# A change to a kernel

A Trainium2 kernel in raw Bass. Each change is traced through the code before it is run; then its result is given, and at the end why.

## The inputs

From the reference program:

~~~python
kernel_name = 'mk_audio_tower_d2_tok_audfeat2048_r4_93aef8'
~~~

The reference program's inputs, by name, type and shape:

~~~text
x: float32 [16, 750, 512]
L0_attn_W_dt_in: float32 [64, 512]
L0_attn_W_dt_out: float32 [512, 64]
L0_attn_b_dt_out: float32 [512]
L0_attn_W_B: float32 [16, 512]
L0_attn_W_C: float32 [16, 512]
L0_attn_D: float32 [512]
L0_attn_A_log: float32 [512, 16]
L0_ffn_w_gate: float32 [2048, 512]
L0_ffn_w_up: float32 [2048, 512]
L0_ffn_w_down: float32 [512, 2048]
L1_attn_W_in: float32 [512, 1536]
L1_attn_b_in: float32 [1536]
L1_attn_W_out: float32 [512, 512]
L1_attn_b_out: float32 [512]
L1_attn_gamma: float32 [512]
L1_attn_beta: float32 [512]
L1_ffn_W1: float32 [2048, 512]
L1_ffn_W2: float32 [512, 2048]
~~~

## The kernel

This version passes the check below. Parts that the changes do not touch are left out, as marked.

~~~python
import math
import numpy as np
import concourse.bass as bass
from concourse import mybir
from contextlib import ExitStack
def audio_tower(nc, x, w_dt_in, w_dt_out, b_dt_out, w_b, w_c, d_skip, a_log,
                w_gate, w_up, w_down, w_in, b_in, w_out, b_out, gamma, beta,
                w1, w2, rot_cos, rot_sin, out):
    fp32, bf16, i32 = mybir.dt.float32, mybir.dt.bfloat16, mybir.dt.int32
    fp8 = mybir.dt.float8e4
    ALU = mybir.AluOpType
    ACT = mybir.ActivationFunctionType
    AX = mybir.AxisListType.X
    BATCH, C3, D = x.shape
    SEQ = C3 // 3
    PAIRS = BATCH // 2
    TK = SEQ // 2
    NT = 4
    TOK = NT * TK
    P = 128
    KC = D // P
# ... lines 22 to 24 left out
    FF = w_gate.shape[0]
    FC = FF // P
# ... lines 27 to 38 stand in the diff
    ctx = ExitStack()
    with ctx:
        def sb(name, shape, dt=fp32):
            return ctx.enter_context(nc.sbuf_tensor(name, shape, dt))
        def sem(name):
            return ctx.enter_context(nc.semaphore(name))
        gate8 = sb("gate8", [P, KC, FF], fp8)
        up8 = sb("up8", [P, KC, FF], fp8)
        down8 = sb("down8", [P, FC, D], fp8)
        win = sb("win", [P, KC, 3 * D])
# ... lines 49 to 64 left out
        magic = sb("magic", [P, 1])
        wsum = sb("wsum", [P, 12])
        wmean = sb("wmean", [P, 3])
        wscale = sb("wscale", [P, 3])
# ... lines 69 to 75 stand in the diff
        lg = e[:, 1, 0:TOK]
        nmx = sb("nmx", [P, KC])
# ... lines 78 to 83 left out
        decay = sb("decay", [P, NA, GN, TOK])
        sx = sb("sx", [P, NBUF, GN, TOK])
        bb = sb("bb", [P, 2, GN, TOK])
        cb = sb("cb", [P, 2, GN, TOK])
        hB = sb("hB", [TK, NT, D])
        Z = sb("Z", [P, 4, D])
        X = sb("X", [P, 4, D])
        M = sb("M", [P, 2048])
        N = sb("N", [P, 2048])
        zB = Z[0:TK]
        pbuf = [Z[0:TK].rearrange("p a b -> p (a b)"), N[0:TK, :]]
# ... lines 95 to 97 left out
        zq = pq.rearrange("p (a b) -> p a b", a=NT)
# ... lines 99 to 103 left out
        w1s = [M[:, n * D:(n + 1) * D] for n in range(2)]
        w2s = [M[:, (2 + n) * D:(3 + n) * D] for n in range(2)]
        prod = Z[0:TK]
        yT = Z[:, :, 0:TOK]
        hq = [Z[:, n, 0:TOK] for n in range(4)]
        ob = X[0:TK]
        stT = sb("stT", [TK, 2, 6]); mvT = sb("mvT", [TK, 2, 2]); rT = sb("rT", [TK, 4, 2])
        stB = sb("stB", [TK, NT, 6]); mvB = sb("mvB", [TK, NT, 2]); rB = sb("rB", [TK, 4, 8])
# ... lines 112 to 117 stand in the diff
        small_in = sem("small_in")
        wload = [sem(f"wload{n}") for n in range(2)]
# ... lines 120 to 128 left out
        h_dve, h_sp, h_st, h_free = sem("h_dve"), sem("h_sp"), sem("h_stored"), sem("h_free")
# ... lines 130 to 136 left out
        b_pool, b_free = sem("b_pool"), sem("b_free")
        y_pe, y_ps, y_free = sem("y_pe"), sem("y_ps"), sem("y_free")
# ... lines 139 to 145 stand in the diff
        nn_dve, rot_dve, rn_pe = sem("nn_dve"), sem("rot_dve"), sem("rn_pe")
        a_ps, q_ps, o_ps = sem("a_ps"), sem("q_ps"), sem("o_ps")
# ... lines 148 to 150 left out
        w2_in = [sem(f"w2_in{n}") for n in range(2)]
        w1_free = [sem(f"w1_free{n}") for n in range(2)]
# ... lines 153 to 238 stand in the diff
            for j in range(NT):
                tail += ([("OUT", j)] if b else []) + ([("Y", j)] if s else [])
            return head + body + tail
        def walk(eng, emit, at):
            def rnd(t, s, b, w=None):
                at["t"], at["s"], at["b"] = t, s, b
                for step in order(t is not None, s is not None, b is not None, w):
                    if step[0] in emit:
                        emit[step[0]](*step[1:])
            rnd(0, None, None, 0)
            rnd(1, 0, None, 1)
            with eng.Fori(0, PAIRS - 2) as i:
                rnd(i + 2, i + 1, i)
            rnd(None, PAIRS - 1, PAIRS - 2)
            rnd(None, None, PAIRS - 1)
        def one(ap, i):
            return ap[bass.ds(i, 1)]
# ... lines 256 to 262 stand in the diff
            sp.sem_inc(bc_free[1], 1)
            for n in range(2):
# ... lines 265 to 280 left out
            with nc.allow_non_contiguous_dma(reason="small columns, once"):
                for dst, src in loads:
                    sp.dma_start(dst, src).then_inc(small_in, 16)
# ... lines 284 to 301 left out
            def w_lookup(f):
# ... lines 303 to 308 left out
                if f == FC - 1:
                    w_store(f)
            def t_in(n):
                src = one(x.rearrange("(i b) (g p) n -> i b p g n", b=2, p=TK), at["t"])[:, n]
                sp.dma_start(qkv[0:TK, :, :], src.rearrange("a p g n -> (a p) g n")).then_inc(x_in, 16)
            def t_st(n):
# ... lines 315 to 321 stand in the diff
            def f_bc():
                sp.wait_ge(bc_sp, 1)
                sp.sem_inc(bc_sp, -1)
                sp.dma_start(one(bc_dram, at["s"]).rearrange("a r n -> (a r) n"), proj[RANK:PJ, :]).then_inc(bc_st, 16)
                sp.wait_ge(bc_st, 16)
                sp.sem_inc(bc_st, -16)
            def s_bc(g):
                sp.wait_ge(bc_free[g % 2], 1)
                sp.sem_inc(bc_free[g % 2], -1)
                for dst, r0 in ((bb, GN * g), (cb, NS + GN * g)):
# ... lines 332 to 334 left out
            def load_hb():
                sp.wait_ge(n_free, 1)
                sp.sem_inc(n_free, -1)
                sp.dma_start(N[0:TK, :].rearrange("p (a b) -> p a b", a=NT), one(h_dram, at["s"]).rearrange("a t p n -> p (a t) n")).then_inc(hb_in, 16)
            def stream_w1(f):
# ... lines 340 to 344 left out
                sp.dma_start(w1s[f % 2], wt_dram[f][:, 0:D]).then_inc(w1_in[f % 2], 16)
            def stream_w2(f):
# ... lines 347 to 351 left out
                sp.dma_start(w2s[f % 2], wt_dram[f][:, D:2 * D]).then_inc(w2_in[f % 2], 16)
            def store_out(j):
                sp.wait_ge(out_sp, 1)
                sp.sem_inc(out_sp, -1)
                dst = one(out.rearrange("(i b) (t p) n -> i (b t) p n", b=2, p=TK), at["b"])[:, j]
                sp.dma_start(dst.rearrange("a p n -> (a p) n"), ob[:, j, :]).then_inc(out_st, 16)
# ... lines 358 to 361 left out
        def _(pe):
            at = {}
# ... lines 364 to 405 left out
            def t_v(n):
                pe.wait_ge(x_in, 16)
                pe.sem_inc(x_in, -16)
                for half in range(2):
                    pe.wait_ge(bank_free[half], 1)
                    pe.sem_inc(bank_free[half], -1)
                    for c in range(2):
                        for k in range(2):
                            sc = 2 * half + c
# ... lines 415 to 417 left out
            def t_s(n, c):
# ... lines 419 to 423 left out
            def t_e(n, c):
# ... lines 425 to 460 left out
            def f_d(c):
# ... lines 462 to 477 left out
            def a_t(j):
                pe.wait_ge(zq_pe, 1)
                pe.sem_inc(zq_pe, -1)
# ... lines 481 to 485 left out
            def gate_up(j, c):
# ... lines 487 to 506 left out
            def down(j):
# ... lines 508 to 522 left out
            def key_value(j):
# ... lines 524 to 573 left out
            def ff_down(f):
# ... lines 575 to 584 left out
                last.then_inc(yf_ps if f == FC - 1 else w2_free[f % 2], 1)
# ... lines 586 to 589 left out
        def _(act):
            at = {}
            A = nc.scalar.activation
            def self_done(n=1):
                act.wait_ge(act_link, n)
                act.sem_inc(act_link, -n)
            act.sem_inc(b_free, NBUF)
            act.sem_inc(a_free, NA)
            act.wait_ge(small_in, 16 * 16)
            act.sem_inc(small_in, -(16 * 16))
            A(acoef[:, :, :], acoef[:, :, :], ACT.Exp).then_inc(act_link, 1)
# ... lines 601 to 604 left out
            A(wproj[:, :, :], bank[0][:, :].rearrange("p (c n) -> p c n", c=KC)[:, :, 0:PJ], ACT.Copy).then_inc(bank_free[0], 1)
            A(wdt[:, :], bank[1][0:RANK, :], ACT.Copy).then_inc(bank_free[1], 1)
            A(acoef[:, :, :], acoef[:, :, :], ACT.Copy, scale=-1.0).then_inc(act_link, 1)
            self_done()
            act.sem_inc(setup_sp, 1)
            def w_ternary(n):
                m, q = n // 4, n % 4
                for g in range(4):
# ... lines 613 to 615 left out
                    dst = down8[:, 4 * g:4 * g + 4, q * P:(q + 1) * P]
                    if m < 2:
                        dst = (gate8, up8)[m][:, :, (4 * q + g) * P:(4 * q + g + 1) * P]
                    A(dst, src, ACT.Copy, saturate=False).then_inc(bank_free[2 + g], 1)
                act.sem_inc(tern_free, 1)
            def w_lookup(f):
# ... lines 622 to 624 left out
                for half in range(2):
                    act.wait_ge(wt_ps, 1)
                    act.sem_inc(wt_ps, -1)
                    A(M[:, 1024 * (f % 2) + half * D:1024 * (f % 2) + (half + 1) * D], bank[2 + 2 * (f % 2) + half][:, :], ACT.Copy)\
                        .then_inc(act_link, 1)
                act.wait_ge(act_link, 2)
                act.sem_inc(act_link, -2)
# ... lines 632 to 638 left out
            def t_v(n):
                for half in range(2):
                    act.wait_ge(vt_ps, 1)
                    act.sem_inc(vt_ps, -1)
                    A(vT[:, 2 * half:2 * half + 2, :].rearrange("p a n -> p (a n)"), bank[half][:, 0:TOK], ACT.Copy)\
                        .then_inc(bank_free[half], 1)
            def t_s(n, c):
                act.wait_ge(mx_act, 1)
                act.sem_inc(mx_act, -1)
                A(e[:, c, :], bank[c % 2][:, :], ACT.Exp, bias=nms[:, c:c + 1], scale=SOFT_SCALE,
                  accum_out=rsum[:, c:c + 1]).then_inc(e_exp, 1)
            def t_e(n, c):
                if c % 2 == 0:
                    act.wait_ge(et_ps_a, 1)
# ... lines 653 to 664 stand in the diff
                A(u[:, c, :], bank[c % 2][:, 0:TOK], ACT.Copy).then_inc(bank_free[c % 2], 1)
            def f_p():
# ... lines 667 to 669 left out
                A(proj, bank[0][0:PJ, 0:TOK], ACT.Copy).then_inc(bank_free[0], 1)
            def f_d(c):
# ... lines 672 to 676 left out
                A(lg, bank[b][:, 0:TOK], ACT.Abs, bias=bdt[:, c:c + 1]).then_inc(act_link, 1)
                self_done()
                act.sem_inc(bank_free[b], 1)
                A(lg, lg, ACT.Exp, scale=-1.0).then_inc(act_link, 1)
                self_done()
                A(lg, lg, ACT.Ln, bias=1.0).then_inc(lg_dve, 1)
# ... lines 683 to 694 left out
            def a_t(j):
# ... lines 696 to 701 left out
                A(xq[:, :, j * TK:(j + 1) * TK], src, ACT.Copy).then_inc(bank_free[6 + j % 2], 1)
            def square(j, c):
                act.wait_ge(p_act, 1)
                act.sem_inc(p_act, -1)
                act.sem_inc(bank_free[2 + 2 * (c % 2)], 1)
                act.sem_inc(bank_free[3 + 2 * (c % 2)], 1)
                if c > 0:
                    act.wait_ge(square_done, 1)
                    act.sem_inc(square_done, -1)
                A(junk[:, :], pbuf[j % 2][:, c * D:(c + 1) * D], ACT.Square, accum_out=ss[:, j % 2, c:c + 1])\
                    .then_inc(square_done, 1)
            def gate_up(j, c):
                act.wait_ge(g_ps, 1)
                act.sem_inc(g_ps, -1)
                A(pbuf[j % 2][:, c * D:(c + 1) * D], bank[2 + 2 * (c % 2)][0:TK, :], ACT.Silu, scale=cB[:, 2, j:j + 1])\
                    .then_inc(g_dve, 1)
                if c > 0:
                    square(j, c - 1)
            def gate_up_last(j):
# ... lines 721 to 733 stand in the diff
                    act.sem_inc(pt_ps, -1)
                    src = bankb[6 + half].rearrange("p (k n) -> p k n", n=P)[:, :, 0:TK]
                    A(pT[:, 8 * half:8 * half + 8, 0:TK], src, ACT.Copy).then_inc(bank_free[6 + half], 1)
            def x_t(c, which):
                act.wait_ge(xt_ps, 1)
                act.sem_inc(xt_ps, -1)
                if which == 1:
                    A(xT[:, c, :], bank[6 + c % 2][:, 0:TOK], ACT.Identity, scale=gcol[:, c:c + 1], bias=bcol[:, c:c + 1])\
                        .then_inc(bank_free[6 + c % 2], 1)
                else:
                    A(xT[:, c, :], bank[6 + c % 2][:, 0:TOK], ACT.Copy).then_inc(bank_free[6 + c % 2], 1)
            def key_value(j):
                act.wait_ge(kv_act, 1)
                act.sem_inc(kv_act, -1)
                for o in range(2):
                    A(junk[:, :], kv[j % 2][:, o, :], ACT.Square, accum_out=n2[:, o, j:j + 1]).then_inc(act_link, 1)
                    self_done()
                act.sem_inc(nn_dve, 1)
            def ff_up(f):
# ... lines 753 to 755 left out
                A(hq[f % 4], bank[6 + f % 2][:, 0:TOK], ACT.Identity, scale=10.0, bias=magic[:, :]).then_inc(hq_dve, 1)
            def ff_down(f):
                act.wait_ge(gl_act, 1)
                act.sem_inc(gl_act, -1)
                A(hq[f % 4], hq[f % 4], ACT.Gelu_apprx_tanh, scale=float(np.float32(0.1))).then_inc(af_pe, 1)
            walk(act, {"T_v": t_v, "T_s": t_s, "T_e": t_e, "T_h": t_h, "F_z": f_z, "F_p": f_p, "F_d": f_d, "E": decays,
                       "A_t": a_t, "G": gate_up, "Gl": gate_up_last, "Qb": quant,
                       "Qc": quant_out, "X_t": x_t, "KV": key_value, "H": ff_up, "Y2": ff_down, "WT": w_ternary,
                       "WL": w_lookup}, at)
        @block.vector
        def _(dve):
            at = {}
            V = nc.vector
            def link(ins):
# ... lines 770 to 782 stand in the diff
                link(V.tensor_reduce(wsum[:, n:n + 1], (Z, X)[n % 2][:, :, :].rearrange("p a b -> p (a b)"), AX, ALU.add,
                                     apply_absolute_value=True))
                dve.sem_inc(wfree[n % 2], 1)
            def w_means():
# ... lines 787 to 789 left out
                link(V.tensor_reduce(wmean[:, :], bank[2][:, 0:12].rearrange("p (a b) -> p a b", b=4), AX, ALU.add))
                dve.sem_inc(bank_free[2], 1)
                link(V.tensor_scalar(wmean[:, :], wmean[:, :], 1.0 / (FF * D), 1e-5, ALU.mult, ALU.max))
                link(V.reciprocal(wscale[:, :], wmean[:, :]))
            def w_ternary(n):
# ... lines 795 to 803 left out
                V.tensor_scalar(tern, src, wscale[:, m:m + 1], 0.5, ALU.mult, ALU.is_gt).then_inc(dve_link, 1)
                V.tensor_scalar(neg, src, wscale[:, m:m + 1], -0.5, ALU.mult, ALU.is_lt).then_inc(dve_link, 1)
# ... lines 806 to 814 left out
            def t_s(n, c):
# ... lines 816 to 818 left out
                V.tensor_scalar(nms[:, c:c + 1], nmx[:, c:c + 1], -SOFT_SCALE, None, ALU.mult).then_inc(mx_act, 1)
            def t_n(n, c):
                dve.wait_ge(e_exp, 1)
                dve.sem_inc(e_exp, -1)
                link(V.reciprocal(rinv[:, c:c + 1], rsum[:, c:c + 1]))
                V.tensor_scalar(e[:, c, :], e[:, c, :], rinv[:, c:c + 1], None, ALU.mult).then_inc(bank_free[c % 2], 1)
            def t_e(n, c):
# ... lines 826 to 828 left out
                    V.tensor_copy(eT[:, c, :], bank[1][:, :]).then_inc(bank_free[1], 1)
# ... lines 830 to 839 stand in the diff
                    V.bn_aggr(mvT[:, j, :], stT[:, j, :]).then_inc(dve_link, 1)
# ... lines 841 to 854 stand in the diff
                V.tensor_scalar(dt[:, c, :], bank[(c + 1) % 2][:, 0:TOK], bdt[:, c:c + 1], 0.0, ALU.add, ALU.max)\
# ... lines 856 to 858 left out
                link(V.tensor_tensor(dt[:, c, :], dt[:, c, :], lg, ALU.add))
# ... lines 860 to 862 left out
                link(V.tensor_tensor(u[:, c, :], u[:, c, :], dt[:, c, :], ALU.mult))
# ... lines 864 to 873 left out
            def scan(n):
# ... lines 875 to 889 left out
                V.tensor_tensor(sx[:, n % NBUF], sx[:, n % NBUF], cb[:, g % 2], ALU.mult).then_inc(b_pool, 1)
            def y_add(j):
# ... lines 892 to 900 left out
            def stats():
                for j in range(NT):
                    V.bn_stats(stB[:, j, :], hB[:, j, :]).then_inc(dve_link, 1)
                dve.wait_ge(dve_link, NT)
                dve.sem_inc(dve_link, -NT)
                for j in range(NT):
                    V.bn_aggr(mvB[:, j, :], stB[:, j, :]).then_inc(dve_link, 1)
                dve.wait_ge(dve_link, NT)
                dve.sem_inc(dve_link, -NT)
            def centre(rcol):
                for j in range(NT):
                    V.tensor_scalar(zB[:, j, :], hB[:, j, :], mvB[:, j, 0:1], rB[:, 1, rcol + j:rcol + j + 1],
                                    ALU.subtract, ALU.mult).then_inc(dve_link, 1)
                dve.wait_ge(dve_link, NT)
                dve.sem_inc(dve_link, -NT)
# ... lines 916 to 942 stand in the diff
                dve.wait_ge(u_ps, 1)
# ... lines 944 to 964 stand in the diff
                    dve.sem_inc(q_dve, -1)
                    sl = slice(half * 1024, (half + 1) * 1024)
                    V.tensor_scalar(pq[:, sl], pbuf[j % 2][:, sl], MAGIC, None, ALU.subtract).then_inc(pq_pe, 1)
# ... lines 968 to 973 stand in the diff
                stats()
                V.tensor_scalar(rB[:, 0, 0:NT], mvB[:, :, 1], 1.0 + 1e-5, 1e-10, ALU.mult, ALU.add).then_inc(dve_link, 1)
# ... lines 976 to 982 stand in the diff
                V.scalar_tensor_tensor(cB[:, 6, :], mvB[:, :, 0], -1.0, rB[:, 1, NT:2 * NT], ALU.mult, ALU.mult).then_inc(dve_link, 1)
                dve.wait_ge(dve_link, 2)
                dve.sem_inc(dve_link, -2)
                for j in range(NT):
                    V.tensor_scalar(hB[:, j, :], hB[:, j, :], cB[:, 5, j:j + 1], cB[:, 6, j:j + 1], ALU.mult, ALU.add)\
                        .then_inc(hb_pool, 1)
            def key_value(j):
# ... lines 990 to 1001 left out
            def key_times_value(j):
                h = D // 2
                V.tensor_tensor(prod[:, j, h:D], kv[j % 2][:, 0, h:D], kv[j % 2][:, 1, h:D], ALU.mult).then_inc(dve_link, 1)
                dve.wait_ge(rot_dve, 1)
                dve.sem_inc(rot_dve, -1)
                V.tensor_tensor(prod[:, j, 0:h], rot[j % 2][:, 0, :], rot[j % 2][:, 1, :], ALU.mult).then_inc(dve_link, 1)
                dve.wait_ge(dve_link, 2)
                dve.sem_inc(dve_link, -2)
                dve.wait_ge(nn_dve, 1)
# ... lines 1011 to 1017 stand in the diff
                dve.wait_ge(a_ps, 1)
                dve.sem_inc(a_ps, -1)
                link(V.tensor_reduce(acol[:, :, :], bank[6][:, 0:4 * KC].rearrange("p (b k t) -> p b k t", b=2, k=KC), AX, ALU.add))
                dve.sem_inc(bank_free[6], 1)
                link(V.tensor_scalar(acol[:, :, :], acol[:, :, :], 0.5, 0.5, ALU.mult, ALU.add))
            def q_t(c):
                dve.wait_ge(q_ps, 1)
                dve.sem_inc(q_ps, -1)
                for b in range(2):
                    V.tensor_scalar(yT[:, c, b * SEQ:(b + 1) * SEQ], bank[2 + c][:, b * SEQ:(b + 1) * SEQ], bq[:, c:c + 1],
                                    acol[:, b, c:c + 1], ALU.add, ALU.mult).then_inc(dve_link, 1)
# ... lines 1029 to 1031 left out
            def attn_out(j):
# ... lines 1033 to 1036 left out
                link(V.tensor_tensor(hB[:, j, :], bank[2 + j][0:TK, :], hB[:, j, :], ALU.add))
                dve.sem_inc(bank_free[2 + j], 1)
# ... lines 1039 to 1045 stand in the diff
                dve.wait_ge(hq_dve, 1)
                dve.sem_inc(hq_dve, -1)
                dve.sem_inc(bank_free[6 + f % 2], 1)
                link(V.tensor_scalar(hq[f % 4], hq[f % 4], MAGIC - 32768.0, MAGIC + 32767.0, ALU.max, ALU.min))
                V.tensor_scalar(hq[f % 4], hq[f % 4], MAGIC, None, ALU.subtract).then_inc(gl_act, 1)
            def final(j):
# ... lines 1052 to 1054 left out
                    dve.sem_inc(w2_free[1], 1)
# ... lines 1056 to 1063 stand in the diff
            at = {}
            G = nc.gpsimd
            def link(ins):
                ins.then_inc(pool_link, 1)
                pool.wait_ge(pool_link, 1)
                pool.sem_inc(pool_link, -1)
            pool.sem_inc(y_free, 1)
            link(G.memset(ident[:, :], 0.0))
            link(G.affine_select(out=ident[:, :], in_=ident[:, :], compare_op=ALU.not_equal, fill=1.0, base=0,
# ... lines 1073 to 1078 left out
            def y_start():
# ... lines 1080 to 1083 left out
                for c in range(KC):
                    G.tensor_scalar(yacc[:, c, :], u[:, c, :], dcol[:, c:c + 1], None, ALU.mult).then_inc(pool_link, 1)
                pool.wait_ge(pool_link, KC)
                pool.sem_inc(pool_link, -KC)
                pool.sem_inc(y0_dve, 1)
            def reduce_states(n):
# ... lines 1090 to 1099 left out
            def add_bout():
# ... lines 1101 to 1105 left out
            def rotary(j):
# ... lines 1107 to 1111 left out
                pair = kv[j % 2][:, :, 0:D // 2].rearrange("p a (n two) -> p a n two", two=2)
                ro = rot[j % 2].rearrange("p a (n two) -> p a n two", two=2)
                x1, x2 = pair[:, :, :, 0], pair[:, :, :, 1]
                for first, second, op, o in ((x1, x2, ALU.subtract, 0), (x2, x1, ALU.add, 1)):
                    G.tensor_tensor(rt1, first, cs, ALU.mult).then_inc(pool_link, 1)
                    G.tensor_tensor(rt2, second, sn, ALU.mult).then_inc(pool_link, 1)
                    pool.wait_ge(pool_link, 2)
# ... lines 1119 to 1125 stand in the diff
def kernel(**inputs):
    import numpy as _np
# ... lines 1128 to 1132 left out
    for name in _INS:
        a = _np.ascontiguousarray(inputs[name])
        arrays[f"in_{name}"] = a
        args.append(nc.dram_tensor(f"in_{name}", a.shape, _mybir.dt.from_np(a.dtype), kind="ExternalInput").ap())
# ... lines 1137 to 1139 left out
    for name, a in (("rot_cos", _np.cos(ang)), ("rot_sin", _np.sin(ang))):
        a = a.astype(_np.float32)
        arrays[name] = a
        args.append(nc.dram_tensor(name, a.shape, _mybir.dt.float32, kind="ExternalInput").ap())
    shape = (inputs["x"].shape[0], seq, inputs["x"].shape[2])
    args.append(nc.dram_tensor("out_0", shape, _mybir.dt.float32, kind="ExternalOutput").ap())
# ... lines 1146 to 1148 left out
~~~

## The check

Each version is built for the chip and then run in the instruction-level simulator with its race detector on. The run must end, and the outputs must be finite and agree with the reference within bounds. A version can fail by a data race, a semaphore race, a deadlock, NaN or inf, wrong values, a read of memory that it has not written, or a refusal by the build. The simulator fills memory that was never written with NaN and refuses most reads of bytes that still belong to an earlier tile.

## Change 1, to the kernel above

~~~diff
--- before.py
+++ after.py
@@ -27,12 +27,13 @@
     GN = 2
     GROUPS = NS // GN
     STEPS = GROUPS * KC
-    NA, NBUF = 3, 2
+    NA, NBUF = 4, 2
     AHEAD = 3
     MAGIC = 12582912.0
     SOFT_SCALE = 1.0 / math.sqrt(SEQ)
     RSQRT_SEED = 1597463007.0
-    PACE = (0.5, 0.5, 0.5)
+    AT_G, AT_X, AT_KV = (0.1, 0.2), (1, 3), (1, 1)
+    AT_Q, AT_O, AT_H, AT_Y = (1.5, 1), (1.5, 1), (0.5, 0.2), (0.5, 0.2)
     h_dram = nc.dram_tensor("h_scratch", [PAIRS, NT, TK, D], fp32, kind="Internal").ap()
     bc_dram = nc.dram_tensor("bc_scratch", [PAIRS, 2 * NS, TOK], fp32, kind="Internal").ap()
     wt_dram = nc.dram_tensor("ffn_weights_scratch", [FC, P, 2 * D], fp32, kind="Internal").ap()
@@ -69,7 +70,6 @@
         qkv = sb("qkv", [P, 6, D])
         e = sb("e", [P, KC, D])
         vT = sb("vT", [P, KC, SEQ])
-        h_sb = sb("h_sb", [TK, 2, D])
         z = sb("z", [TK, NT, D])
         eT = qkv[:, 0:4, :]
         proj = e[0:PJ, 0, 0:TOK]
@@ -112,6 +112,7 @@
         cB = sb("cB", [TK, 8, NT])
         pc = sb("pc", [TK, 8, 4]); ss = sb("ss", [TK, 2, 4]); n2 = sb("n2", [TK, 2, NT])
         acol = sb("acol", [P, 2, KC])
+        pm = sb("pm", [TK, 4]); sc = sb("sc", [TK, 8, 4])
         junk = sb("junk", [TK, D], bf16)
         bank = [ctx.enter_context(nc.psum_tensor(f"bank{n}", [P, 512], fp32)) for n in range(8)]
         bankb = [b[:, :].bitcast(bf16) for b in bank]
@@ -139,7 +140,8 @@
         hb_in = sem("hb_in")
         zq_pe, xq_ps = sem("zq_pe"), sem("xq_ps")
         g_ps, u_ps, g_dve, p_act = sem("g_ps"), sem("u_ps"), sem("g_dve"), sem("p_act")
-        ss_dve, k_act, q_dve = sem("ss_dve"), sem("k_act"), sem("q_dve")
+        ss_pool, m_pool, c4_dve = sem("ss_pool"), sem("m_pool"), sem("c4_dve")
+        k_act, q_dve, p_dve, pm_dve = sem("k_act"), sem("q_dve"), sem("p_dve"), sem("pm_dve")
         pq_pe, pt_ps, d_ps = sem("pq_pe"), sem("pt_ps"), sem("d_ps")
         z1_pe, xt_ps, hb_pool, hb_dve = sem("z1_pe"), sem("xt_ps"), sem("hb_pool"), sem("hb_dve")
         kv_ps, kv_act, kv_pool = sem("kv_ps"), sem("kv_act"), sem("kv_pool")
@@ -153,86 +155,87 @@
         w2_free = [sem(f"w2_free{n}") for n in range(2)]
         hf_ps, hq_dve, gl_act, af_pe, yf_ps = sem("hf_ps"), sem("hq_dve"), sem("gl_act"), sem("af_pe"), sem("yf_ps")
         out_sp, out_st = sem("out_sp"), sem("out_stored")
-        dve_link, act_link, pool_link = sem("dve_link"), sem("act_link"), sem("pool_link")
+        dve_link, dve_side, act_link, pool_link = sem("dve_link"), sem("dve_side"), sem("act_link"), sem("pool_link")
         mul_b_done, scan_done, square_done = sem("mul_b_done"), sem("scan_done"), sem("square_done")
         bank_free = [sem(f"bank_free{n}") for n in range(8)]
         block = ctx.enter_context(nc.Block())
-        def merge(*streams):
-            keyed = []
+        def merge(spine, *streams):
+            res, at_, got = [], [0] * len(streams), [0.0] * len(streams)
+            for step, *shares in spine:
+                res.append(step)
+                for n, stream in enumerate(streams):
+                    total = sum(w for _, w in stream)
+                    share = sum(row[1 + n] for row in spine)
+                    got[n] += shares[n] / share * total
+                    while at_[n] < len(stream) and got[n] >= stream[at_[n]][1] - 1e-9:
+                        got[n] -= stream[at_[n]][1]
+                        res.append(stream[at_[n]][0])
+                        at_[n] += 1
             for n, stream in enumerate(streams):
-                total, at_ = sum(w for _, w in stream), 0.0
-                for k, (step, w) in enumerate(stream):
-                    keyed.append(((at_ + PACE[n] * w) / max(total, 1e-9), n, k, step))
-                    at_ += w
-            return [step for *_, step in sorted(keyed)]
+                res += [step for step, _ in stream[at_[n]:]]
+            return res
         def steps_t():
             out_ = []
             for n in range(2):
                 out_ += [(("T_in", n), 1), (("T_v", n), 3), (("T_s", n, 0), 2), (("T_s", n, 1), 2), (("T_n", n, 0), 2),
                          (("T_s", n, 2), 2), (("T_n", n, 1), 2), (("T_s", n, 3), 2), (("T_n", n, 2), 2), (("T_n", n, 3), 2)]
-                out_ += [(("T_e", n, c), 2) for c in range(4)] + [(("T_h", n, 0), 4), (("T_h", n, 1), 4), (("T_ln", n), 4), (("T_st", n), 1)]
+                out_ += [(("T_e", n, c), 2) for c in range(4)] + [(("T_h", n, 0), 4), (("T_h", n, 1), 4), (("T_ln", n), 4), (("T_st", n), 1), (("T_c", n), 3)]
             return out_
         def steps_b():
             out_ = []
             for j in range(NT + 2):
                 if j < NT:
-                    out_ += [(("G", j, 0), 2)]
+                    out_ += [(("G", j, 0), *AT_G)]
                 if j > 1:
-                    out_ += [(("Dn", j - 2), 3)]
+                    out_ += [(("Dn", j - 2), *AT_G)]
+                if j < NT:
+                    out_ += [(("G", j, 1), *AT_G)]
                 if 0 < j <= NT:
-                    out_ += [(("Qa", j - 1), 3)]
+                    out_ += [(("Qb", j - 1), *AT_G)]
                 if j < NT:
-                    out_ += [(("G", j, 1), 2)]
+                    out_ += [(("G", j, 2), *AT_G), (("G", j, 3), *AT_G), (("Gl", j), 0, 0)]
                 if 0 < j <= NT:
-                    out_ += [(("Qb", j - 1), 2)]
-                if j < NT:
-                    out_ += [(("G", j, 2), 2), (("G", j, 3), 2), (("Gl", j), 0.5)]
-                if 0 < j <= NT:
-                    out_ += [(("Qp", j - 1), 2), (("Qc", j - 1), 1)]
-            out_ += [(("X1",), 8)] + [(("X_t", c, 1), 1) for c in range(KC)]
+                    out_ += [(("Qp", j - 1), *AT_G), (("Qc", j - 1), *AT_G)]
+            out_ += [(("X1",), *AT_X)] + [(("X_t", c, 1), 0, 0) for c in range(KC)]
             for j in range(NT + 1):
                 if j < NT:
-                    out_ += [(("KV", j), 7)]
+                    out_ += [(("KV", j), *AT_KV)]
                 if j > 0:
-                    out_ += [(("KP", j - 1), 1)]
-            out_ += [(("Qt", c), 3.5) for c in range(KC)]
-            out_ += [(("A1",), 4)]
-            out_ += [(("W1", 0), 0), (("W2", 0), 0), (("W1", 1), 0), (("W2", 1), 0), (("HB",), 0)]
-            out_ += [(("Qv", c), 1) for c in range(KC)] + [(("O", j), 3.5) for j in range(NT)]
-            out_ += [(("X2",), 8)] + [(("X_t", c, 2), 1) for c in range(KC)]
+                    out_ += [(("KP", j - 1), 0, 0)]
+            out_ += [(("Qt", c), *AT_Q) for c in range(KC)]
+            out_ += [(("A1",), *AT_X)]
+            out_ += [(("W1", 0), 0, 0), (("W2", 0), 0, 0), (("W1", 1), 0, 0), (("W2", 1), 0, 0), (("HB",), 0, 0)]
+            out_ += [(("Qv", c), 0, 0) for c in range(KC)] + [(("O", j), *AT_O) for j in range(NT)]
+            out_ += [(("X2",), *AT_X)] + [(("X_t", c, 2), 0, 0) for c in range(KC)]
             for f in range(-AHEAD, FC):
                 g = f + AHEAD
                 if g < FC:
-                    out_ += [(("H", g), 3.4)]
+                    out_ += [(("H", g), *AT_H)]
                     if g + 2 < FC:
-                        out_ += [(("W1", g + 2), 0)]
+                        out_ += [(("W1", g + 2), 0, 0)]
                 if f >= 0:
-                    out_ += [(("Y2", f), 3.4)]
+                    out_ += [(("Y2", f), *AT_Y)]
                     if f + 2 < FC:
-                        out_ += [(("W2", f + 2), 0)]
+                        out_ += [(("W2", f + 2), 0, 0)]
             return out_
         def steps_s():
-            out_ = [(("BC", 0), 0), (("E", 0), 0), (("E", 1), 0)]
+            out_ = [(("BC", 0), 0)] + [(("E", k), 0) for k in range(2)]
             for n in range(STEPS):
                 if n % KC == 0 and n // KC + 1 < GROUPS:
                     out_ += [(("BC", n // KC + 1), 0)]
                 if n % 2 == 0:
-                    out_ += [(("E", k), 0) for k in (n + 2, ) if k < STEPS]
-                    out_ += [(("SC", n), 1)]
-                    out_ += [(("E", k), 0) for k in (n + 3, ) if k < STEPS]
-                else:
-                    out_ += [(("SC", n), 1)]
+                    out_ += [(("E", k), 0) for k in (n + 2, n + 3) if k < STEPS]
+                out_ += [(("SC", n), 1)]
             return out_
         def steps_w(part):
             if part == 0:
-                return [(("WM", n), 1) for n in range(12)] + [(("WS",), 1)]
-            return [(("WT", n), 4) for n in range(12)] + [(("WL", f), 2) for f in range(FC)]
+                return [(("WM", n), 1, 1) for n in range(12)] + [(("WS",), 1, 1)]
+            return [(("WT", n), 4, 4) for n in range(12)] + [(("WL", f), 2, 2) for f in range(FC)]
         def order(t, s, b, w=None):
             head = [("F_z", 0), ("F_z", 1), ("A_l1",), ("F_z", 2), ("F_z", 3), ("F_p",), ("A_l2",), ("F_d", 0), ("F_bc",),
                     ("F_d", 1), ("A_l3",), ("F_d", 2), ("F_d", 3)] + [("A_t", j) for j in range(NT)]
             head = [step for step in head if (s if step[0][0] == "F" else b)]
-            body = merge(steps_s() if s else [], steps_t() if t else [],
-                         steps_b() if b else steps_w(w) if w is not None else [])
+            body = merge(steps_b() if b else steps_w(w), steps_s() if s else [], steps_t() if t else [])
             if not s:
                 body = [step for step in body if step[0] != "HB"]
             tail = [] if b or not s else [("HB",)]
@@ -256,7 +259,6 @@
         @block.sync
         def _(sp):
             at = {}
-            sp.sem_inc(h_free, 1)
             sp.sem_inc(wfree[0], 1)
             sp.sem_inc(wfree[1], 1)
             sp.sem_inc(bc_free[0], 1)
@@ -315,7 +317,7 @@
                 sp.wait_ge(h_sp, 1)
                 sp.sem_inc(h_sp, -1)
                 dst = one(h_dram, at["t"])[:, 2 * n:2 * n + 2].rearrange("a t p n -> p (a t) n")
-                sp.dma_start(dst, h_sb[:, :, :]).then_inc(h_st, 16)
+                sp.dma_start(dst, z[:, 2 * n:2 * n + 2, :]).then_inc(h_st, 16)
                 sp.wait_ge(h_st, 16)
                 sp.sem_inc(h_st, -16)
                 sp.sem_inc(h_free, 1)
@@ -653,12 +655,9 @@
                     act.sem_inc(et_ps_a, -1)
                     A(eT[:, c, :], bank[0][:, :], ACT.Copy).then_inc(bank_free[0], 1)
             def t_h(n, c):
-                if c == 0:
-                    act.wait_ge(h_free, 1)
-                    act.sem_inc(h_free, -1)
                 act.wait_ge(h_ps, 1)
                 act.sem_inc(h_ps, -1)
-                A(h_sb[:, c, :], bank[c][0:TK, :], ACT.Copy).then_inc(h_dve, 1)
+                A(z[:, 2 * n + c, :], bank[c][0:TK, :], ACT.Copy).then_inc(h_dve, 1)
             def f_z(c):
                 act.wait_ge(zt_ps, 1)
                 act.sem_inc(zt_ps, -1)
@@ -721,13 +720,13 @@
                 square(j, 3)
                 act.wait_ge(square_done, 1)
                 act.sem_inc(square_done, -1)
-                act.sem_inc(ss_dve, 1)
+                act.sem_inc(ss_pool, 1)
             def quant(j):
                 act.wait_ge(k_act, 1)
                 act.sem_inc(k_act, -1)
                 for half in range(2):
                     v = pbuf[j % 2][:, half * 1024:(half + 1) * 1024]
-                    A(v, v, ACT.Identity, scale=pc[:, 5, 0:1], bias=magic[0:TK, :]).then_inc(q_dve, 1)
+                    A(v, v, ACT.Identity, scale=pc[:, 5, j:j + 1], bias=magic[0:TK, :]).then_inc(q_dve, 1)
             def quant_out(j):
                 for half in range(2):
                     act.wait_ge(pt_ps, 1)
@@ -770,13 +769,20 @@
                 ins.then_inc(dve_link, 1)
                 dve.wait_ge(dve_link, 1)
                 dve.sem_inc(dve_link, -1)
-            def rsqrt(w, y, t, n):
-                link(V.tensor_scalar(t.bitcast(i32), w.bitcast(i32), 1, None, ALU.logical_shift_right))
-                link(V.tensor_scalar(y.bitcast(i32), t.bitcast(i32), -1.0, RSQRT_SEED, ALU.mult, ALU.add))
+            def rsqrt(w, y, t, between=()):
+                between = list(between)
+                def step(ins):
+                    ins.then_inc(dve_link, 1)
+                    if between:
+                        between.pop(0)()
+                    dve.wait_ge(dve_link, 1)
+                    dve.sem_inc(dve_link, -1)
+                step(V.tensor_scalar(y.bitcast(i32), w.bitcast(i32), -0.5, RSQRT_SEED, ALU.mult, ALU.add))
                 for _ in range(3):
-                    link(V.scalar_tensor_tensor(t, y, -0.5, y, ALU.mult, ALU.mult))
-                    link(V.tensor_tensor(t, t, w, ALU.mult))
-                    link(V.scalar_tensor_tensor(y, t, 1.5, y, ALU.add, ALU.mult))
+                    step(V.scalar_tensor_tensor(t, y, -0.5, y, ALU.mult, ALU.mult))
+                    step(V.tensor_tensor(t, t, w, ALU.mult))
+                    step(V.scalar_tensor_tensor(y, t, 1.5, y, ALU.add, ALU.mult))
+                assert not between
             def w_abs(n):
                 dve.wait_ge(wload[n % 2], 16)
                 dve.sem_inc(wload[n % 2], -16)
@@ -830,10 +836,11 @@
             def t_ln(n):
                 dve.wait_ge(h_dve, 2)
                 dve.sem_inc(h_dve, -2)
+                dve.sem_inc(h_sp, 1)
                 dve.sem_inc(bank_free[0], 1)
                 dve.sem_inc(bank_free[1], 1)
                 for j in range(2):
-                    V.bn_stats(stT[:, j, :], h_sb[:, j, :]).then_inc(dve_link, 1)
+                    V.bn_stats(stT[:, j, :], z[:, 2 * n + j, :]).then_inc(dve_link, 1)
                 dve.wait_ge(dve_link, 2)
                 dve.sem_inc(dve_link, -2)
                 for j in range(2):
@@ -841,14 +848,16 @@
                 dve.wait_ge(dve_link, 2)
                 dve.sem_inc(dve_link, -2)
                 link(V.tensor_scalar(rT[:, 0, :], mvT[:, :, 1], 1e-5, None, ALU.add))
-                rsqrt(rT[:, 0, :], rT[:, 1, :], rT[:, 2, :], 2)
+                rsqrt(rT[:, 0, :], rT[:, 1, :], rT[:, 2, :])
+            def t_c(n):
+                dve.wait_ge(h_free, 1)
+                dve.sem_inc(h_free, -1)
                 for j in range(2):
-                    V.tensor_scalar(z[:, 2 * n + j, :], h_sb[:, j, :], mvT[:, j, 0:1], rT[:, 1, j:j + 1],
+                    V.tensor_scalar(z[:, 2 * n + j, :], z[:, 2 * n + j, :], mvT[:, j, 0:1], rT[:, 1, j:j + 1],
                                     ALU.subtract, ALU.mult).then_inc(dve_link, 1)
                 dve.wait_ge(dve_link, 2)
                 dve.sem_inc(dve_link, -2)
                 dve.sem_inc(z_pe, 1)
-                dve.sem_inc(h_sp, 1)
             def f_d(c):
                 dve.wait_ge(dt_ps, 1)
                 dve.sem_inc(dt_ps, -1)
@@ -916,27 +925,31 @@
             def ln_1():
                 stats()
                 link(V.tensor_scalar(rB[:, 0, 0:NT], mvB[:, :, 1], 1.0 + 1e-6, 1e-11, ALU.mult, ALU.add))
-                rsqrt(rB[:, 0, 0:NT], rB[:, 1, 0:NT], rB[:, 2, 0:NT], NT)
+                def centred(j):
+                    V.tensor_scalar(zB[:, j, :], hB[:, j, :], mvB[:, j, 0:1], None, ALU.subtract).then_inc(dve_side, 1)
+                def largest(j):
+                    dve.wait_ge(dve_side, j + 1)
+                    V.tensor_reduce(cB[:, 0, j:j + 1], zB[:, j, :], AX, ALU.max, apply_absolute_value=True).then_inc(dve_side, 1)
+                rsqrt(rB[:, 0, 0:NT], rB[:, 1, 0:NT], rB[:, 2, 0:NT],
+                      [lambda j=j: centred(j) for j in range(NT)] + [lambda j=j: largest(j) for j in range(NT)])
+                dve.wait_ge(dve_side, 2 * NT)
+                dve.sem_inc(dve_side, -2 * NT)
             def ln_2():
-                centre(0)
-                for j in range(NT):
-                    V.tensor_reduce(cB[:, 0, j:j + 1], zB[:, j, :], AX, ALU.max, apply_absolute_value=True).then_inc(dve_link, 1)
-                dve.wait_ge(dve_link, NT)
-                dve.sem_inc(dve_link, -NT)
-            def ln_3():
-                link(V.tensor_scalar(cB[:, 0, :], cB[:, 0, :], 1e-5, None, ALU.max))
-                link(V.reciprocal(cB[:, 1, :], cB[:, 0, :]))
-                V.tensor_scalar(cB[:, 2, :], cB[:, 0, :], 1.0 / 127.0, wmean[0:TK, 0:1], ALU.mult, ALU.mult).then_inc(dve_link, 1)
-                V.tensor_scalar(cB[:, 3, :], cB[:, 0, :], 1.0 / 127.0, wmean[0:TK, 1:2], ALU.mult, ALU.mult).then_inc(dve_link, 1)
-                V.tensor_scalar(cB[:, 1, :], cB[:, 1, :], 127.0, None, ALU.mult).then_inc(dve_link, 1)
+                link(V.tensor_tensor(cB[:, 0, :], cB[:, 0, :], rB[:, 1, 0:NT], ALU.mult))
+                link(V.tensor_scalar(cB[:, 0, :], cB[:, 0, :], 1e-5, 1.0 / 127.0, ALU.max, ALU.mult))
+                V.reciprocal(cB[:, 1, :], cB[:, 0, :]).then_inc(dve_link, 1)
+                V.tensor_scalar(cB[:, 2, :], cB[:, 0, :], wmean[0:TK, 0:1], None, ALU.mult).then_inc(dve_link, 1)
+                V.tensor_scalar(cB[:, 3, :], cB[:, 0, :], wmean[0:TK, 1:2], None, ALU.mult).then_inc(dve_link, 1)
                 dve.wait_ge(dve_link, 3)
                 dve.sem_inc(dve_link, -3)
+                link(V.tensor_tensor(cB[:, 1, :], cB[:, 1, :], rB[:, 1, 0:NT], ALU.mult))
+            def ln_3():
                 for j in range(NT):
                     V.tensor_scalar(zB[:, j, :], zB[:, j, :], cB[:, 1, j:j + 1], MAGIC, ALU.mult, ALU.add).then_inc(dve_link, 1)
-                dve.wait_ge(dve_link, NT)
+                for j in range(NT):
+                    dve.wait_ge(dve_link, j + 1)
+                    V.tensor_scalar(zq[:, j, :], zB[:, j, :], MAGIC, None, ALU.subtract).then_inc(zq_pe, 1)
                 dve.sem_inc(dve_link, -NT)
-                for j in range(NT):
-                    V.tensor_scalar(zq[:, j, :], zB[:, j, :], MAGIC, None, ALU.subtract).then_inc(zq_pe, 1)
             def gate_up(j, c):
                 dve.wait_ge(g_dve, 1)
                 dve.sem_inc(g_dve, -1)
@@ -944,21 +957,24 @@
                 dve.sem_inc(u_ps, -1)
                 v = pbuf[j % 2][:, c * D:(c + 1) * D]
                 V.scalar_tensor_tensor(v, bank[3 + 2 * (c % 2)][0:TK, :], cB[:, 3, j:j + 1], v, ALU.mult, ALU.mult)\
-                    .then_inc(p_act, 1)
+                    .then_inc(p_dve, 1)
+                if c > 0:
+                    largest_p(j, c - 1)
+                dve.wait_ge(p_dve, c + 1)
+                dve.sem_inc(p_act, 1)
+            def largest_p(j, c):
+                V.tensor_reduce(pm[:, c:c + 1], pbuf[j % 2][:, c * D:(c + 1) * D], AX, ALU.max, apply_absolute_value=True)\
+                    .then_inc(pm_dve, 1)
             def quant_scale(j):
-                dve.wait_ge(ss_dve, 1)
-                dve.sem_inc(ss_dve, -1)
-                V.tensor_reduce(pc[:, 0, 0:1], pbuf[j % 2], AX, ALU.max, apply_absolute_value=True).then_inc(dve_link, 1)
-                V.tensor_reduce(pc[:, 1, 0:1], ss[:, j % 2, :], AX, ALU.add).then_inc(dve_link, 1)
-                dve.wait_ge(dve_link, 2)
-                dve.sem_inc(dve_link, -2)
-                link(V.tensor_scalar(pc[:, 1, 0:1], pc[:, 1, 0:1], 1.0 / FF, 1e-6, ALU.mult, ALU.add))
-                rsqrt(pc[:, 1, 0:1], pc[:, 2, 0:1], pc[:, 3, 0:1], 1)
-                link(V.tensor_scalar(pc[:, 4, 0:1], pc[:, 0, 0:1], pc[:, 2, 0:1], 1e-5, ALU.mult, ALU.max))
-                link(V.reciprocal(pc[:, 5, 0:1], pc[:, 4, 0:1]))
-                link(V.tensor_scalar(pc[:, 5, 0:1], pc[:, 5, 0:1], 127.0, pc[:, 2, 0:1], ALU.mult, ALU.mult))
+                dve.sem_inc(p_dve, -4)
+                largest_p(j, 3)
+                dve.wait_ge(pm_dve, 4)
+                dve.sem_inc(pm_dve, -4)
+                link(V.tensor_reduce(pc[:, 0, j:j + 1], pm[:, :], AX, ALU.max))
+                dve.sem_inc(m_pool, 1)
+                link(V.tensor_scalar(pc[:, 5, j:j + 1], pc[:, 0, j:j + 1], 1e-8, 1.0 / 127.0, ALU.max, ALU.mult))
+                link(V.reciprocal(pc[:, 5, j:j + 1], pc[:, 5, j:j + 1]))
                 dve.sem_inc(k_act, 1)
-                link(V.tensor_scalar(cB[:, 4, j:j + 1], pc[:, 4, 0:1], 1.0 / 127.0, wmean[0:TK, 2:3], ALU.mult, ALU.mult))
             def quant(j):
                 for half in range(2):
                     dve.wait_ge(q_dve, 1)
@@ -968,6 +984,8 @@
             def down(j):
                 dve.wait_ge(d_ps, 1)
                 dve.sem_inc(d_ps, -1)
+                dve.wait_ge(c4_dve, 1)
+                dve.sem_inc(c4_dve, -1)
                 link(V.scalar_tensor_tensor(hB[:, j, :], bank[6][0:TK, :], cB[:, 4, j:j + 1], hB[:, j, :], ALU.mult, ALU.add))
                 dve.sem_inc(bank_free[6], 1)
             def x1():
@@ -976,7 +994,7 @@
                 V.tensor_scalar(rB[:, 0, NT:2 * NT], mvB[:, :, 1], 1e-5, None, ALU.add).then_inc(dve_link, 1)
                 dve.wait_ge(dve_link, 2)
                 dve.sem_inc(dve_link, -2)
-                rsqrt(rB[:, 0, :], rB[:, 1, :], rB[:, 2, :], 2 * NT)
+                rsqrt(rB[:, 0, :], rB[:, 1, :], rB[:, 2, :])
                 centre(0)
                 dve.sem_inc(z1_pe, 1)
                 V.tensor_scalar(cB[:, 5, :], rB[:, 1, NT:2 * NT], 1.0, None, ALU.add).then_inc(dve_link, 1)
@@ -1011,7 +1029,7 @@
                 dve.sem_inc(nn_dve, -1)
             def col_sums():
                 link(V.tensor_tensor(n2[:, 1, :], n2[:, 0, :], n2[:, 1, :], ALU.mult))
-                rsqrt(n2[:, 1, :], n2[:, 0, :], cB[:, 7, :], NT)
+                rsqrt(n2[:, 1, :], n2[:, 0, :], cB[:, 7, :])
                 dve.sem_inc(rn_pe, 1)
                 dve.sem_inc(m_free, 4)
                 dve.sem_inc(n_free, 1)
@@ -1039,7 +1057,7 @@
             def x2():
                 stats()
                 link(V.tensor_scalar(rB[:, 0, 0:NT], mvB[:, :, 1], 1e-5, None, ALU.add))
-                rsqrt(rB[:, 0, 0:NT], rB[:, 1, 0:NT], rB[:, 2, 0:NT], NT)
+                rsqrt(rB[:, 0, 0:NT], rB[:, 1, 0:NT], rB[:, 2, 0:NT])
                 centre(0)
                 dve.sem_inc(z1_pe, 1)
             def ff_up(f):
@@ -1056,8 +1074,8 @@
                 link(V.tensor_tensor(ob[:, j, :], bank[2 + j][0:TK, :], hB[:, j, :], ALU.add))
                 dve.sem_inc(bank_free[2 + j], 1)
                 dve.sem_inc(out_sp, 1)
-            walk(dve, {"T_s": t_s, "T_n": t_n, "T_e": t_e, "T_ln": t_ln, "F_d": f_d, "SC": scan, "Y": y_add,
-                       "A_l1": ln_1, "A_l2": ln_2, "A_l3": ln_3, "G": gate_up, "Qa": quant_scale, "Qb": quant, "Dn": down, "X1": x1, "KV": key_value,
+            walk(dve, {"T_s": t_s, "T_n": t_n, "T_e": t_e, "T_ln": t_ln, "T_c": t_c, "F_d": f_d, "SC": scan, "Y": y_add,
+                       "A_l1": ln_1, "A_l2": ln_2, "A_l3": ln_3, "G": gate_up, "Gl": quant_scale, "Qb": quant, "Dn": down, "X1": x1, "KV": key_value,
                        "KP": key_times_value, "A1": col_sums, "WM": w_abs, "WS": w_means, "WT": w_ternary, "Qv": q_t, "O": attn_out, "X2": x2, "H": ff_up, "OUT": final}, at)
         @block.gpsimd
         def _(pool):
@@ -1119,7 +1137,24 @@
                     pool.sem_inc(pool_link, -2)
                     link(G.tensor_tensor(ro[:, :, :, o], rt1, rt2, op))
                 pool.sem_inc(rot_dve, 1)
-            walk(pool, {"F_p": y_start, "SC": reduce_states, "X1": add_bout, "KV": rotary}, at)
+            def token_scale(j):
+                w, y, t, v = (sc[:, r, j:j + 1] for r in range(4))
+                pool.wait_ge(ss_pool, 1)
+                pool.sem_inc(ss_pool, -1)
+                link(G.tensor_tensor(sc[:, 4, 0:2], ss[:, j % 2, 0:2], ss[:, j % 2, 2:4], ALU.add))
+                link(G.tensor_tensor(w, sc[:, 4, 0:1], sc[:, 4, 1:2], ALU.add))
+                link(G.tensor_scalar(w, w, 1.0 / FF, 1e-6, ALU.mult, ALU.add))
+                link(G.tensor_scalar(y.bitcast(i32), w.bitcast(i32), -0.5, RSQRT_SEED, ALU.mult, ALU.add))
+                for _ in range(3):
+                    link(G.tensor_scalar(t, y, y, w, ALU.mult, ALU.mult))
+                    link(G.tensor_scalar(t, t, -0.5, 1.5, ALU.mult, ALU.add))
+                    link(G.tensor_tensor(y, y, t, ALU.mult))
+                pool.wait_ge(m_pool, 1)
+                pool.sem_inc(m_pool, -1)
+                link(G.tensor_scalar(v, y, pc[:, 0, j:j + 1], 1e-5, ALU.mult, ALU.max))
+                link(G.tensor_scalar(cB[:, 4, j:j + 1], v, 1.0 / 127.0, wmean[0:TK, 2:3], ALU.mult, ALU.mult))
+                pool.sem_inc(c4_dve, 1)
+            walk(pool, {"Gl": token_scale, "F_p": y_start, "SC": reduce_states, "X1": add_bout, "KV": rotary}, at)
 _INS = ["x", "L0_attn_W_dt_in", "L0_attn_W_dt_out", "L0_attn_b_dt_out", "L0_attn_W_B", "L0_attn_W_C", "L0_attn_D",
         "L0_attn_A_log", "L0_ffn_w_gate", "L0_ffn_w_up", "L0_ffn_w_down", "L1_attn_W_in", "L1_attn_b_in",
         "L1_attn_W_out", "L1_attn_b_out", "L1_attn_gamma", "L1_attn_beta", "L1_ffn_W1", "L1_ffn_W2"]
~~~

### Trace

1. Hunks in order.
- Constants: `NA` goes from 3 to 4, and the `AT_*` tuples replace `PACE`.
- `h_sb` is removed, `pm` and `sc` are added.
- Semaphores `ss_pool, m_pool, c4_dve, p_dve, pm_dve, dve_side` are new.
- `merge` is rewritten around a spine. `T_c` is added, `Qa` is dropped, and the E order changes.
- SP: the initial `h_free` increment goes, and `T_st` reads `z`.
- ACT: `t_h` writes `z`, `Gl` increments `ss_pool`, and quant reads `pc[:, 5, j:j+1]`.
- DVE: new `rsqrt`, `t_ln`/`t_c`, `ln_1` to `ln_3`, `largest_p`, `quant_scale`, and a `c4_dve` wait in `down`.
- Pool: `token_scale` reads `ss` and `pc`, and writes `sc` and `cB[:, 4]`.

2. Space. `decay` grows by GN*TOK*4 = 8*TOK bytes, at most 4096, because TOK columns fit a 512-column bank. `h_sb` returned 2*D*4 = 4096 bytes, with D = 512 from the bank-wide copies. `pm` and `sc` add 16 + 128 bytes. The total cannot be formed from the printed lines, and net growth is tiny at worst.

3. Does the decay ring overflow or deadlock? E0 and E1 come first, then E2 and E3 before SC0: four slots, NA = 4. At n = 2, E4 and E5 reuse slots 0 and 1, freed by SC0 and SC1. In the middle, E(n+3) needs SC(n-1), which precedes it. At the end, `if k < STEPS` stops the list. The exact release stands in left-out scan lines, but the distance fits.

4. Can `z` be overwritten while the store or PE reads it? `t_h` waits `h_ps`, and DVE waits `h_dve` 2 before `dve.sem_inc(h_sp, 1)`. SP waits `h_st` 16 and then increments `h_free`; `t_c` waits `h_free` 1 before writing in place. PE reads the previous pair's z in F_z, earlier than its T_h matmuls, and matmuls complete in order, so `h_ps` covers that. With the initial increment gone, `h_free` runs 0, 1, 0 per half. T_st stands before T_c in the list, so there is no cycle. The second half's `h_dve` increments need banks 0 and 1, released after the -2.

5. `rsqrt` takes ten steps (1 + 9), and `ln_1` supplies eight callbacks, so the assert holds. Callbacks 1 to 4 centre and 5 to 8 reduce. `largest(0)` waits `dve_side` 1 and `largest(3)` waits 4, and DVE increments arrive in FIFO order. The final wait is 8, then -8. A_l1 and A_l2 are adjacent on DVE, so writing Z in `ln_1` moves it past no other DVE step. The seed is w*-0.5+SEED on int32 views, as the shift form gave to within rounding.

6. Values. absmax(centred)*rstd is clamped at 1e-5 and divided by 127. Its reciprocal times rstd is the same factor as before. `pc[:, 5]` is 127/max(m, 1e-8), mathematically the old value except for tiny m. The -0.5*y*y*w + 1.5 iteration on Pool is the same Newton step. Pool operands are all SBUF, and both scalars are fp32 [P, 1].

7. `p_dve`: waits are 1 to 4 within one j, then -4. `pm_dve` waits 4, then -4. The `pm` reduction is linked before `largest_p(j+1, 0)` overwrites column 0. `k_act` follows all four maxima, so ACT's in-place quantising cannot pass their reads.

8. `cB[:, 4, j]`: Pool writes it, links, increments `c4_dve`, and `down(j)` waits. `pc[:, 0, j]` has a column per j and `m_pool` orders its read. `m_pool` and `ss_pool` may reach 2, but each has one in-order producer and one consumer.

9. `ss` has only two rows, `ss[:, j % 2, :]`. Pool reads row 0 in `G.tensor_tensor(sc[:, 4, 0:2], ss[:, j % 2, 0:2], ...)` for j = 0. ACT writes row 0 again at j = 2, through `accum_out=ss[:, j % 2, c:c + 1]`. What makes ACT wait for Pool? The only return from `token_scale` is `c4_dve`, waited in DVE `down(0)`.

10. The order in iteration 2 is G(2,0), Dn(0), G(2,1). ACT issues square(2,0) inside its `gate_up(2, 1)`. It waits `g_ps` for (2,1), and `p_act` for (2,0). DVE raises that `p_act` in `gate_up(2, 0)`, before it reaches `down(0)` and the `c4_dve` wait. PE's `g_ps` comes from G(2,1). Its wait lines are left out, but the visible releases of banks 4 and 5 in the gate steps come from ACT's `square`. So square(2,0) does not depend on `down(0)`; square(2,1) does, by the next `p_act`.

11. Could an interleaved step close it? For T, the share sum is 33.8 and the weight 88, so each G-type step adds 0.52. T_s(0,0) (cumulative 6) comes out after spine step 12, G(2,0), still before Dn(0). The next, at 8, comes at step 16, after G(2,1). For the scan, the share sum is 38.2; if STEPS is 32 (NS is not printed), SC(0) also comes after step 12 and SC(1) near step 24. Pool returns `b_free`, but the NBUF = 2 credits are back before a round's `token_scale(0)`, so DVE SC(0) needs nothing that Pool issues from `token_scale(0)` on. Nothing lies between Dn(0) and G(2,1).

12. The old code had DVE read `ss` in Qa(0), before its own later `p_act` increments, which did order it. Moving the read to Pool removes that edge. At j = 3, square(3,0) against `token_scale(1)` has the same shape: Dn(1) follows G(3,0). Pool normally reads long before, but time is not an ordering. The Trainium skill's "Architecture — The Big Picture" says engines run in parallel and synchronise only through semaphores.

13. Remaining places. `ln_3` waits `dve_link` j+1 over four in-order increments, then -4. `merge` with an empty stream adds zero and pops nothing. Pool's Gl stands before the Dn that needs it, so no deadlock appears.

14. Weighing. The one open place is column 0 of `ss`, Pool read against ACT accumulator write, with no semaphore path in the printed lines. The left-out PE and scan lines, and the unseen NS, could still supply one. The rest closes, so a data race is the forecast.

Verdict before the run: it fails with a data race (chance of passing: 36 in 100).

### Result

The version failed with a data race.

~~~text
RaceCondition: Single-core race (core 0)
WRITE(ss) without proper synchronization with prior op READ(ss) which is Pool instruction #84, but this WRITE is only synchronized with Pool instructions through #83.
Prior Instruction I-11894 :  PL TensorTensor out=[dt.float32@sc_set+16:[[32, 125], [1, 2]]] in=[dt.float32@ss_set:[[8, 125], [1, 2]], dt.float32@ss_set+2:[[8, 125], [1, 2]]] op=AluOpType.add  update:S[pool_link]++1
Current Instruction I-5554 : ACT Activation out=[dt.bfloat16@junk_set:[[512, 125], [1, 512]], dt.float32@ss_set:[[8, 125], [1, 1]]] in=[dt.float32@Z_set:[[2048, 125], [1, 512]], 0, 1, 0] func=ActivationFunctionType.Square  update:S[square_done]++1
~~~

## Trying a fix

Steps 9 to 12 found this: Pool instruction #84, I-11894, is `token_scale`'s first add, and ACT's I-5554 is `square` writing column 0 of the reused `ss` row, ordered only through #83. One row per `j` removes the reuse; trimming unused `sc` rows pays for it.

~~~diff
--- before.py
+++ after.py
@@ -111,7 +111,7 @@
         stB = sb("stB", [TK, NT, 6]); mvB = sb("mvB", [TK, NT, 2]); rB = sb("rB", [TK, 4, 8])
         cB = sb("cB", [TK, 8, NT])
-        pc = sb("pc", [TK, 8, 4]); ss = sb("ss", [TK, 2, 4]); n2 = sb("n2", [TK, 2, NT])
+        pc = sb("pc", [TK, 8, 4]); ss = sb("ss", [TK, NT, 4]); n2 = sb("n2", [TK, 2, NT])
         acol = sb("acol", [P, 2, KC])
-        pm = sb("pm", [TK, 4]); sc = sb("sc", [TK, 8, 4])
+        pm = sb("pm", [TK, 4]); sc = sb("sc", [TK, 5, 4])
         junk = sb("junk", [TK, D], bf16)
         bank = [ctx.enter_context(nc.psum_tensor(f"bank{n}", [P, 512], fp32)) for n in range(8)]
@@ -708,5 +708,5 @@
                     act.wait_ge(square_done, 1)
                     act.sem_inc(square_done, -1)
-                A(junk[:, :], pbuf[j % 2][:, c * D:(c + 1) * D], ACT.Square, accum_out=ss[:, j % 2, c:c + 1])\
+                A(junk[:, :], pbuf[j % 2][:, c * D:(c + 1) * D], ACT.Square, accum_out=ss[:, j, c:c + 1])\
                     .then_inc(square_done, 1)
             def gate_up(j, c):
@@ -1142,5 +1142,5 @@
                 pool.wait_ge(ss_pool, 1)
                 pool.sem_inc(ss_pool, -1)
-                link(G.tensor_tensor(sc[:, 4, 0:2], ss[:, j % 2, 0:2], ss[:, j % 2, 2:4], ALU.add))
+                link(G.tensor_tensor(sc[:, 4, 0:2], ss[:, j, 0:2], ss[:, j, 2:4], ALU.add))
                 link(G.tensor_tensor(w, sc[:, 4, 0:1], sc[:, 4, 1:2], ALU.add))
                 link(G.tensor_scalar(w, w, 1.0 / FF, 1e-6, ALU.mult, ALU.add))
~~~

Within a pair no `ss` row is written twice. In the next pair, row j is rewritten only after `down(j)` waited for `c4_dve`, which follows Pool's linked reads. `ss` gains 32 bytes per partition and `sc` loses 48, since only rows 0 to 4 are used. No semaphore count changes. The remaining risk is a second race that the first one hid, in the moved reads or in left-out lines. Chance of passing: 85 in 100.

The patched version passed the check.

The run confirms that the message is gone and that no other fault shows; the patched version was not run on a chip. It cures the fault by removing the reuse, adds no wait and takes back no part of the change. The `sc` trim was not tested alone. "Within a pair no `ss` row is written twice" is loose to the point of false: `square` writes each row four times, once per column, and it is no element that is written twice. A semaphore from Pool to ACT would also mend it, at the price of a wait.

## Why change 1 failed

The rule is that engines synchronise only through semaphores; it comes from the Trainium skill's "Architecture — The Big Picture". Before the change DVE read `ss` itself, ahead of its own later `p_act` increments, and ACT waited for those. After it, DVE waits for Pool's `c4_dve` only in `down(0)`, which stands after the `p_act` increment that releases square(2,0). A chip is exposed too: a late Pool would use a square sum of a later `j` in the scale of an earlier one. That was not run.

The trace in hindsight. The forecast was right. Steps 9, 10 and 12 decided it, and they hold.

Recounted and holding: share sums 38.2 and 33.8, weight 88, 0.52 per G-type step, T steps after spine steps 12 and 16.

Step 3 leaned on left-out scan lines, step 10 on left-out PE lines, and step 11 on a guessed STEPS of 32. The result settles the doubt of step 14: no unseen line ordered the read before the write. The patched version also bears out the closings on `z`, `p_dve` and the decay ring in the simulator.

To carry over. When a read of a reused buffer moves to another engine, find the semaphore path from that read to the write that reuses the slot. Where the path runs through a third engine, check that this engine's wait stands before the increment that releases the write.
